# A change to a kernel

A Trainium2 kernel in raw Bass. Each change is traced through the code before it is run; then its result is given, and at the end why.

## The kernel

This version passes the check below. Parts that the changes do not touch are left out, as marked.

~~~python
import concourse.bass as bass
from concourse import mybir
from contextlib import ExitStack
F32 = mybir.dt.float32
I32 = mybir.dt.int32
ALU = mybir.AluOpType
ACT = mybir.ActivationFunctionType
AXX = mybir.AxisListType.X
class Chain:
    def __init__(self, eng, sem):
        self.eng, self.sem, self.n, self.passed = eng, sem, 0, 0
    def mark(self, ins):
        ins.then_inc(self.sem, 1)
        self.n += 1
        return self.n
    def need(self, n):
        self.eng.wait_ge(self.sem, self.passed + n)
        self.eng.nop(nofuse=True)
    def step(self, ins):
        self.need(self.mark(ins))
def wait(eng, sem, value):
    if isinstance(value, int) and value <= 0:
        return
    eng.wait_ge(sem, value)
    eng.nop(nofuse=True)
LAG = 5
def over_groups(eng, groups, body, chain=None, per_pass=0):
    pairs = (groups - LAG) // 2
    assert LAG + 2 * pairs == groups
    for i in range(LAG):
        body(i, i % 2, i // 2)
    n = chain.n if chain else 0
    with eng.Fori(0, pairs) as k:
        if chain:
            chain.passed = k * per_pass
        body(k * 2 + LAG, LAG % 2, k + LAG // 2)
        body(k * 2 + LAG + 1, (LAG + 1) % 2, k + (LAG + 1) // 2)
    if chain:
        assert chain.n - n == per_pass, chain.n - n
        chain.n, chain.passed = n + pairs * per_pass, 0
    for i in range(groups, groups + LAG):
        body(i, i % 2, i // 2)
def gnn(nc, x, src, dst, edge_attr, edge_w, edge_w2, W, b, deg_coeff, coeff_param, scale_param,
        We1, be1, We2, be2, Wn1, bn1, Wn2, bn2, out):
    N, F = x.shape
    E, EF = edge_attr.shape
    P = 128
    T = -(-E // P)
    G = 4
    GROUPS = T // G
    assert T == GROUPS * G
    FULL = E // T
    REST = E - FULL * T
    assert FULL == P - 1
    TRASH = N
    R = 8
    CH = P * R
    HALF = GROUPS
    B_STEP = -(-(N - CH - HALF * CH) // (HALF - 1))
    B0 = N - CH - (HALF - 1) * B_STEP
    assert B0 <= HALF * CH and B_STEP <= CH
    EPS_LN, EPS_SIM = 1e-5, 1e-8
    ZR = -(-(N + P) // (GROUPS * P)) * P
    sums = nc.dram_tensor("prop_sums", [GROUPS * ZR, F], F32, kind="Internal").ap()
    aggs = nc.dram_tensor("message_sums", [GROUPS * ZR, F], F32, kind="Internal").ap()
    src_rows = nc.dram_tensor("src_rows", [1 + T, P], F32, kind="Internal").ap()
    ctx = ExitStack()
    with ctx:
        def sb(name, shape, dt=F32):
            return ctx.enter_context(nc.sbuf_tensor(name, shape, dt))
        def ps(name):
            return ctx.enter_context(nc.psum_tensor(name, [P, 512], F32))
        def sem(name):
            return ctx.enter_context(nc.semaphore(name))
        ident = sb("ident", [P, P])
        lower = sb("lower", [P, P])
        ones = sb("ones", [1, P])
        no_src = sb("no_src", [1, P])
        lane = sb("lane", [P, 1])
        wt = sb("wt", [P, 9, P])
        w2x = sb("w2x", [P, F])
        wmean = sb("wmean", [P, 1])
        w2c = sb("w2c", [P, F])
        w2z = sb("w2z", [P, F])
        wh_w = sb("wh_w", [P, P])
        wc_w = sb("wc_w", [P, F])
        z_w = sb("z_w", [P, P])
        n2_w = sb("n2_w", [P, P])
        brow = sb("brow", [P, F])
        brow_c = sb("brow_c", [P, F])
        zrow = sb("zrow", [P, F])
        be2_row = sb("be2_row", [P, F])
        bn2_row = sb("bn2_row", [P, F])
        bn2_c = sb("bn2_c", [P, F])
        zrow8 = sb("zrow8", [1, R, F])
        n2row8 = sb("n2row8", [1, R, F])
        rmean = sb("rmean", [P, 3])
        be1_col = sb("be1_col", [F, 1])
        bn1_col = sb("bn1_col", [P, 1])
        par = sb("par", [P, 6])
        pe_ = sb("par_e", [P, 8])
        cs = sb("cs", [P, 3])
        src_i = sb("src_i", [P, T], I32)
        dst_i = sb("dst_i", [P, T], I32)
        src_f = sb("src_f", [P, T])
        dst_f = sb("dst_f", [P, T])
        base = sb("base", [P, T])
        ew = sb("ew", [P, T])
        ew2 = sb("ew2", [P, T])
        tmp_a = sb("tmp_a", [P, T])
        tmp_b = sb("tmp_b", [P, T])
        gat_idx = sb("gat_idx", [P, T + 2 * G, 2], I32)
        off_trash = sb("off_trash", [P, T])
        sct_idx = sb("sct_idx", [P, T], I32)
        ef = sb("ef", [P, T, EF])
        srct = sb("srct", [P, 2, P])
        y_all = sb("y_all", [P, T, 2 * F])
        stage = y_all[:, 0:9, :]
        gi = [sb(f"gi{q}", [P, G, 2], I32) for q in range(2)]
        si = [sb(f"si{q}", [P, G], I32) for q in range(2)]
        xg = [sb(f"xg{q}", [P, G, 2 * F]) for q in range(2)]
        xt = sb("xt", [P, G * P])
        efg = sb("efg", [P, P])
        eft = sb("eft", [P, P])
        ht = sb("ht", [F, G * P])
        srcb = sb("srcb", [P, G, P])
        same = [sb(f"same{q}", [P, G, P]) for q in range(2)]
        before = sb("before", [P, G, P])
# ... lines 129 to 141 left out
        NE = 2 * G
# ... lines 143 to 155 left out
        zero = sb("zero", [P, ZR // P * F])
# ... lines 157 to 160 left out
        sums_zero = sem("sums_zero"); aggs_zero = sem("aggs_zero"); ef_in = sem("ef_in")
        wt_ps = sem("wt_ps"); wt_set = sem("wt_set"); weights_set = sem("weights_set")
        srct_ps = sem("srct_ps"); srct_set = sem("srct_set"); src_rows_out = sem("src_rows_out")
        exps = sem("exps"); exp_in = sem("exp_in"); idx_set = sem("idx_set"); src_f_set = sem("src_f_set")
# ... lines 165 to 170 left out
        a_gi = sem("a_gi"); a_xg = [sem("a_xg0"), sem("a_xg1")]
# ... lines 172 to 185 left out
        def min_int(a, b):
            return min(a, b) if isinstance(a, int) else a
        def live(i):
            return not isinstance(i, int) or 0 <= i < GROUPS
        def grp(i):
            return bass.ds(i * G, G)
        def per_edge(a):
            return a[0:FULL * T].rearrange("(p t) -> p t", t=T), a[FULL * T:E].rearrange("(a t) -> a t", a=1)
        def row(a, n=P):
            return a.rearrange("(a f) -> a f", a=1).to_broadcast([n, a.shape[0]])
        N_EDGE = 8
        N_WEIGHT = 22
        block = ctx.enter_context(nc.Block())
        @block.sync
        def _(sp):
            sp.wait_ge(pads_set, 1)
            for a, t in ((src, src_i), (dst, dst_i), (edge_w, ew), (edge_w2, ew2)):
                whole, rest = per_edge(a)
                sp.dma_start(t[0:FULL, :], whole).then_inc(edges_in, 16)
                sp.dma_start(t[FULL:P, 0:REST], rest).then_inc(edges_in, 16)
            sp.dma_start(par[:, 0:3], row(coeff_param)).then_inc(params_in, 16)
            sp.dma_start(par[:, 3:4], row(scale_param)).then_inc(params_in, 16)
            sp.dma_start(par[:, 4:6], row(deg_coeff)).then_inc(params_in, 16)
            loads = [(w2x[0:F, :], W), (w2x[F:P, :], W), (stage[0:F, 0, :], We1[:, 0:P])]
            loads += [(stage[0:F, 1 + j, EF * j:EF * (j + 1)], We1[:, P:P + EF]) for j in range(G)]
            loads += [(stage[0:F, 5, 0:F], We2), (stage[0:F, 6, :], Wn1),
                      (stage[0:F, 7, 0:F], Wn1[:, 0:F]), (stage[F:P, 7, F:P], Wn1[:, 0:F]),
                      (stage[0:F, 8, 0:F], Wn2), (stage[F:P, 8, F:P], Wn2),
                      (brow[:, :], row(b)), (be2_row[:, :], row(be2)), (bn2_row[:, :], row(bn2)),
                      (be1_col[:, :], be1.rearrange("(f a) -> f a", a=1)),
                      (bn1_col[0:F, :], bn1.rearrange("(f a) -> f a", a=1)),
                      (bn1_col[F:P, :], bn1.rearrange("(f a) -> f a", a=1))]
            sp.wait_ge(zero_set, 2)
            for to, of in loads:
                sp.dma_start(to, of).then_inc(weights_in, 16)
            assert len(loads) == N_WEIGHT - 3
            sp.dma_start(sums.rearrange("(c p r) f -> p c (r f)", p=P, c=GROUPS),
                         zero[:, :].unsqueeze(1).to_broadcast([P, GROUPS, ZR // P * F])).then_inc(sums_zero, 16)
            sp.dma_start(ef[0:FULL, :, :], edge_attr[0:FULL * T, :].rearrange("(p t) f -> p t f", t=T)).then_inc(ef_in, 16)
            sp.dma_start(ef[FULL:P, 0:REST, :], edge_attr[FULL * T:E, :].rearrange("(a t) f -> a t f", a=1)).then_inc(ef_in, 16)
            sp.wait_ge(srct_set, 1)
            sp.dma_start(src_rows[0:1, :], no_src[:, :]).then_inc(src_rows_out, 16)
            sp.dma_start(src_rows[1:1 + P, :], srct[:, 0, :]).then_inc(src_rows_out, 16)
            sp.dma_start(src_rows[1 + P:1 + T, :], srct[0:T - P, 1, :]).then_inc(src_rows_out, 16)
            sp.wait_ge(src_rows_out, 48)
            def chunk(a, r0):
                return a[bass.ds(r0, CH), :].rearrange("(p r) f -> p (r f)", r=R)
            def load_srcb(row0, sem_in):
                sp.dma_start(srcb[:, :, :].rearrange("p g e -> p (g e)"),
                             src_rows[bass.ds(row0, G), :].rearrange("(a g) e -> a (g e)", a=1)
                             .to_broadcast([P, G * P])).then_inc(sem_in, 16)
            def load_chunk(i, d0, row_of):
                if live(i):
                    wait(sp, xd_t, i + d0)
                    sp.dma_start(xd[:, :], chunk(x, row_of(i))).then_inc(xd_in, 16)
            def store_chunk(i, d0, row_of):
                if live(i - 5):
                    wait(sp, od_set, i - 5 + d0 + 1)
                    wait(sp, od_out, (i - 5 + d0) * 16)
                    sp.dma_start(chunk(out, row_of(i - 5)), od[:, :]).then_inc(od_out, 16)
            def body_a(i, q, h):
                load_chunk(i, 0, lambda n: n * CH)
                if live(i - 1):
                    wait(sp, a_same, i - 1)
                    load_srcb((i - 1) * G + 1, a_srcb)
                store_chunk(i, 0, lambda n: n * CH)
                if live(i):
                    sp.dma_start(aggs[bass.ds(i * ZR, ZR), :].rearrange("(p r) f -> p (r f)", p=P), zero[:, :])\
                      .then_inc(aggs_zero, 16)
            def body_b(i, q, h):
                load_chunk(i, HALF, lambda n: n * B_STEP + B0)
                if live(i - 2):
                    wait(sp, b_same, i - 2)
                    load_srcb((i - 2) * G + 1, b_srcb)
                store_chunk(i, HALF, lambda n: n * B_STEP + B0)
            def body_c(i, q, h):
                if live(i):
                    wait(sp, c_eq, i)
                    load_srcb(i * G, c_srcb)
# ... lines 265 to 269 left out
            sp.wait_ge(od_out, 16 * 2 * HALF)
        @block.gpsimd
        def _(pool):
            ch = Chain(pool, pool_chain)
            ch.step(nc.gpsimd.memset(ident[:, :], 0.0))
            ch.step(nc.gpsimd.affine_select(out=ident[:, :], in_=ident[:, :], compare_op=ALU.not_equal, fill=1.0,
                                            base=0, pattern=[[-1, P]], channel_multiplier=1))
            ch.step(nc.gpsimd.memset(lower[:, :], 1.0))
            ch.step(nc.gpsimd.affine_select(out=lower[:, :], in_=lower[:, :], compare_op=ALU.is_gt, fill=0.0,
                                            base=0, pattern=[[-1, P]], channel_multiplier=1))
            ch.step(nc.gpsimd.iota(lane[:, :], pattern=[[0, 1]], base=N, channel_multiplier=1,
                                   allow_small_or_imprecise_dtypes=True))
            ch.step(nc.gpsimd.memset(no_src[:, :], -1.0))
            nc.gpsimd.memset(ones[:, :], 1.0).then_inc(consts_set, 1)
            def gather(to, table, index, done):
                nc.gpsimd.indirect_dma_start(to, None, table, bass.IndirectOffsetOnAxis(ap=index, axis=0))\
                    .then_inc(done, 16)
            def add(table, q, j, tile, acc):
                wait(pool, acc, tile * 16)
                nc.gpsimd.indirect_dma_start(table, bass.IndirectOffsetOnAxis(ap=si[q][:, j:j + 1], axis=0),
                                             sm[q][:, j, :], None, compute_op=ALU.add).then_inc(acc, 16)
            def gather_both(table, q, j, done):
                gather(xg[q][:, j, 0:F], table, gi[q][:, j, 0:1], done[q])
                gather(xg[q][:, j, F:2 * F], table, gi[q][:, j, 1:2], done[q])
            def body_a(i, q, h):
                if live(i):
                    wait(pool, a_gi, i + 1)
                    wait(pool, a_xt_ps, i - 1)
                if live(i - 5):
                    wait(pool, a_sum, i - 5 + 1)
                for j in range(G):
                    if live(i):
                        gather_both(x, q, j, a_xg)
                    if live(i - 5):
                        add(sums, 1 - q, j, (i - 5) * G + j, a_acc)
                if isinstance(i, int) and i == 4:
                    pool.wait_ge(sums_zero, 16)
            over_groups(pool, GROUPS, body_a)
            pool.wait_ge(a_acc, 16 * T)
            def body_b(i, q, h):
                if live(i):
                    wait(pool, b_gi, i + 1)
                    wait(pool, b_v, i - 1)
                if live(i - 5):
                    wait(pool, b_sum, i - 5 + 1)
                for j in range(G):
                    if live(i):
                        gather_both(sums, q, j, b_pg)
                    if live(i - 5):
                        add(aggs, 1 - q, j, (i - 5) * G + j, b_acc)
                if isinstance(i, int) and i == 4:
                    pool.wait_ge(aggs_zero, 16 * GROUPS)
            over_groups(pool, GROUPS, body_b)
            pool.wait_ge(b_acc, 16 * T)
            def body_c(i, q, h):
                if live(i):
                    wait(pool, c_gi, i + 1)
                    wait(pool, c_xt_ps, i - 1)
                if live(i - 3):
                    wait(pool, c_out, i - 3 + 1)
                    wait(pool, c_idx, i - 3 + 1)
                for j in range(G):
                    if live(i):
                        gather(xg[q][:, j, F:2 * F], aggs, gi[q][:, j, 0:1], c_ag[q])
                    if live(i - 3):
                        wait(pool, c_sct[j % 2], ((i - 3) * (G // 2) + j // 2) * 16)
                        nc.gpsimd.indirect_dma_start(out, bass.IndirectOffsetOnAxis(ap=si[1 - q][:, j:j + 1], axis=0),
                                                     sm[1 - q][:, j, :], None, bounds_check=N - 1, oob_is_err=False)\
                            .then_inc(c_sct[j % 2], 16)
                if isinstance(i, int) and i == 2:
                    pool.wait_ge(od_out, 16 * 2 * HALF)
            over_groups(pool, GROUPS, body_c)
            for done in c_sct:
                pool.wait_ge(done, 16 * T // 2)
        @block.tensor
        def _(pe):
            mm, tr = nc.tensor.matmul, nc.tensor.transpose
            pe.wait_ge(consts_set, 1)
            pe.wait_ge(src_f_set, 1)
            tr(p_t[:, 0:P], src_f[:, 0:P], ident[:, :])
            tr(p_t[0:T - P, P:2 * P], src_f[:, P:T], ident[:, :]).then_inc(srct_ps, 1)
            pe.wait_ge(weights_in, 16 * (N_WEIGHT - 3))
            for k in range(9):
                last = tr((p_w, p_z, p_s)[k // 4][:, (k % 4) * P:(k % 4 + 1) * P], stage[:, k, :], ident[:, :])
            last.then_inc(wt_ps, 1)
            pe.wait_ge(weights_set, 2)
            def dense_in(d):
                wait(pe, xd_in, d * 16 + 16)
                wait(pe, xdt_set, d)
                for k in range(4):
                    last = tr(p_d[:, k * P:(k + 1) * P], xd[:, k * P:(k + 1) * P], ident[:, :])
                last.then_inc(xd_t, 1)
            def with_row(p, left, right, biases):
                for k in range(4):
                    s = slice(k * P, (k + 1) * P)
                    mm(p[:, s], left[:, s], right, start=True, stop=False)
                    last = mm(p[:, s], ones[:, :], biases[:, 2 * k:2 * k + 2, :].rearrange("a r f -> a (r f)"),
                              start=False, stop=True)
                return last
            def dense_z(d):
                wait(pe, xdt_set, d + 1)
                wait(pe, x1d_set, d)
                with_row(p_e, xdt, z_w[:, :], zrow8).then_inc(zd_ps, 1)
            def dense_t(d, q):
                wait(pe, x1d_set, d + 1)
                wait(pe, x1t_set, d)
                for k in range(4):
                    last = tr(p_x[:, k * P:(k + 1) * P], x1d[q][:, k * P:(k + 1) * P], ident[:, :])
                last.then_inc(x1d_t, 1)
            def dense_h(d):
                wait(pe, x1t_set, d + 1)
                mm(p_t[:, :], wt[:, 7, :], x1t[:, :], start=True, stop=True).then_inc(hd_ps, 1)
            def dense_o(d):
                wait(pe, hd_set, d + 1)
                wait(pe, vd_set, d)
                with_row(p_o, hd, n2_w[:, :], n2row8).then_inc(od_ps, 1)
            def group_sum(p, q, done):
                for j in range(G):
                    last = mm(p[:, j * F:(j + 1) * F], same[q][:, j, :], msg[:, j, :], start=True, stop=True)
                last.then_inc(done, 1)
            def body_a(i, q, h):
                d = i - 3
                if live(i):
# ... lines 393 to 395 left out
                    for j in range(G):
                        last = tr(p_t[:, j * P:(j + 1) * P], xg[q][:, j, :], ident[:, :])
                    last.then_inc(a_xt_ps, 1)
                if live(d):
                    wait(pe, a_sum, i - 3)
# ... lines 401 to 409 left out
                if live(i):
# ... lines 411 to 413 left out
                    for j in range(G):
# ... lines 415 to 417 left out
                        last = mm(p_s[:, j * F:(j + 1) * F], lhs, wc_w[:, :], start=True, stop=True)
                    last.then_inc(a_wh_ps, 1)
                if live(i - 1):
                    dense_z(i - 1)
                if live(d):
                    dense_o(d)
            def body_b(i, q, h):
                g, d = i - 2, i - 3 + HALF
                if live(g):
                    wait(pe, b_x1, g + 1)
                    wait(pe, hd_set, d)
                    for j in range(G):
                        tr(p_t[:, j * P:(j + 1) * P], x1e[:, j, :], ident[:, :])
                    wait(pe, b_ef, g + 1)
                    wait(pe, x1t_set, min_int(d, 2 * HALF))
                    tr(p_x[:, 0:P], efg[:, :], ident[:, :]).then_inc(b_xt_ps, 1)
                if live(i):
                    dense_in(i + HALF)
                if live(i - 3):
                    wait(pe, b_xt, min_int(g + 1, GROUPS))
                    dense_t(d, 1 - q)
                if live(g):
                    wait(pe, b_xt, g + 1)
                    wait(pe, b_h, g)
                    for j in range(G):
                        s = slice(j * P, (j + 1) * P)
                        mm(p_w[0:F, s], wt[:, 0, 0:F], xt[:, s], start=True, stop=False)
                        last = mm(p_w[0:F, s], wt[:, 1 + j, 0:F], eft[:, :], start=False, stop=True)
                    last.then_inc(b_h_ps, 1)
                if live(i - 3):
                    dense_h(d)
                if live(i - 1):
                    dense_z(i - 1 + HALF)
                if live(g):
                    wait(pe, b_h, g + 1)
                    wait(pe, b_m0, g)
                    for j in range(G):
                        last = mm(p_z[:, j * F:(j + 1) * F], ht[:, j * P:(j + 1) * P], wt[0:F, 5, 0:F],
                                  start=True, stop=True)
                    last.then_inc(b_m_ps, 1)
                if live(i - 3):
                    dense_o(d)
                    wait(pe, b_m, i - 3 + 1)
                    wait(pe, b_same, i - 3 + 1)
                    wait(pe, b_sum, i - 3)
                    group_sum(p_s, 1 - q, b_sum_ps)
            def body_c(i, q, h):
                if live(i):
# ... lines 466 to 468 left out
                    for j in range(G):
                        last = tr(p_t[:, j * P:(j + 1) * P], xg[q][:, j, :], ident[:, :])
                    last.then_inc(c_xt_ps, 1)
                    wait(pe, c_xt, i + 1)
                    wait(pe, c_h, i)
                    mm(p_w[0:F, :], wt[:, 6, 0:F], xt[:, :], start=True, stop=True).then_inc(c_h_ps, 1)
                    wait(pe, c_h, i + 1)
                    wait(pe, c_v, i)
                    for j in range(G):
                        last = mm(p_z[:, j * F:(j + 1) * F], ht[:, j * P:(j + 1) * P], n2_w[0:F, 0:F],
                                  start=True, stop=True)
                    last.then_inc(c_o_ps, 1)
            over_groups(pe, GROUPS, body_a)
            over_groups(pe, GROUPS, body_b)
            over_groups(pe, GROUPS, body_c)
        @block.scalar
        def _(act):
            A = nc.scalar.activation
            act.wait_ge(exp_in, 1)
            A(pe_[:, 0:4], pe_[:, 0:4], ACT.Exp)
            A(tmp_a[:, :], tmp_a[:, :], ACT.Exp).then_inc(exps, 1)
            act.wait_ge(exps, 1)
            A(pe_[:, 3:4], pe_[:, 3:4], ACT.Ln, bias=1.0)
            A(tmp_a[:, :], tmp_a[:, :], ACT.Ln, bias=1.0).then_inc(exps, 1)
            act.wait_ge(srct_ps, 1)
            nc.scalar.copy(srct[:, 0, :], p_t[:, 0:P])
            nc.scalar.copy(srct[0:T - P, 1, :], p_t[0:T - P, P:2 * P]).then_inc(srct_set, 1)
            act.wait_ge(wt_ps, 1)
            nc.scalar.copy(wt[:, 0:4, :].rearrange("p k f -> p (k f)"), p_w[:, :])
            nc.scalar.copy(wt[:, 4:8, :].rearrange("p k f -> p (k f)"), p_z[:, :])
            nc.scalar.copy(wt[:, 8, :], p_s[:, 0:P]).then_inc(wt_set, 1)
            act.wait_ge(wt_set, 1)
            nc.scalar.copy(ht[0:1, 0:1], be1_col[0:1, :]).then_inc(weights_set, 1)
            A(xt[0:1, 0:1], be1_col[0:1, :], ACT.Silu)
            def copy_gi(i, q, done):
                nc.scalar.copy(gi[q][:, :, :], gat_idx[:, grp(i), :]).then_inc(done, 1)
            def dense_xt(d):
                wait(act, xd_t, d + 1)
                wait(act, zd_ps, d)
                nc.scalar.copy(xdt[:, :], p_d[:, :]).then_inc(xdt_set, 1)
            def dense_sq(d):
                wait(act, zd_ps, d + 1)
                wait(act, var1_set, d)
                A(sqd[:, :], p_e[:, :], ACT.Square).then_inc(sqd_set, 1)
            def dense_x1t(d):
                wait(act, x1d_t, d + 1)
                wait(act, hd_ps, d)
                nc.scalar.copy(x1t[:, :], p_x[:, :]).then_inc(x1t_set, 1)
            def dense_silu(d):
                wait(act, hd_ps, d + 1)
                wait(act, od_ps, d)
                A(hd[:, :], p_t[:, :], ACT.Silu, bias=bn1_col[:, :]).then_inc(hd_set, 1)
            def dense_sqv(d):
                wait(act, vd_set, d + 1)
                wait(act, var2_set, d)
                A(sqv[:, :], vd[:, :], ACT.Square).then_inc(sqv_set, 1)
            def keep_sum(p, g, q, sum_ps, acc, done):
                wait(act, sum_ps, g + 1)
                wait(act, acc, (g - 1) * (16 * G))
                nc.scalar.copy(si[q][:, :], sct_idx[:, grp(g)])
                nc.scalar.copy(sm[q][:, :, :].rearrange("p g f -> p (g f)"), p[:, 0:G * F]).then_inc(done, 1)
            def body_a(i, q, h):
                if live(i):
                    wait(act, a_xt_ps, i + 1)
                    wait(act, a_wh_ps, i)
                    nc.scalar.copy(xt[:, :], p_t[:, :]).then_inc(a_xt, 1)
                    copy_gi(i + 2, q, a_gi)
                if live(i - 3):
# ... lines 537 to 551 left out
            def body_b(i, q, h):
                g = i - 2
                if live(i - 1):
                    wait(act, b_xt_ps, i - 1)
                    nc.scalar.copy(efg[:, :], ef[:, grp(i - 1), :].rearrange("p g f -> p (g f)")).then_inc(b_ef, 1)
                if live(g):
                    wait(act, b_xt_ps, g + 1)
                    wait(act, b_h_ps, g)
                    nc.scalar.copy(xt[:, :], p_t[:, :])
                    nc.scalar.copy(eft[:, :], p_x[:, 0:P]).then_inc(b_xt, 1)
                    nc.scalar.copy(y_all[:, grp(g), 0:F], x1e[:, :, 0:F]).then_inc(b_keep, 1)
                if live(i - 3):
                    dense_x1t(i - 3 + HALF)
                    wait(act, b_m0, i - 3 + 1)
                    wait(act, b_sum_ps, i - 3)
                    A(msg[:, :, :], prod[:, :, :], ACT.Silu).then_inc(b_m, 1)
                if live(g):
                    wait(act, b_h_ps, g + 1)
                    wait(act, b_m_ps, g)
                    A(ht[:, :], p_w[0:F, :], ACT.Silu, bias=be1_col[:, :]).then_inc(b_h, 1)
                if live(i - 3):
                    dense_silu(i - 3 + HALF)
                if live(i - 4):
                    dense_sqv(i - 4 + HALF)
                if live(i):
                    wait(act, b_v, i + 1)
                    wait(act, b_var, i)
                    A(sq[:, :, :], wh[:, :, :], ACT.Square).then_inc(b_sq, 1)
                    copy_gi(i + 2, q, b_gi)
                if live(i - 1):
                    dense_sq(i - 1 + HALF)
                if live(i):
                    dense_xt(i + HALF)
                if live(i - 3):
                    keep_sum(p_s, i - 3, 1 - q, b_sum_ps, b_acc, b_sum)
            def body_c(i, q, h):
                if live(i):
                    wait(act, c_xt_ps, i - 1)
                    nc.scalar.copy(xg[q][:, :, 0:F], y_all[:, grp(i), 0:F]).then_inc(c_x1, 1)
                if live(i - 1):
                    wait(act, c_v, i)
                    wait(act, c_var, i - 1)
                    A(sq[:, :, 0:F], wh[:, :, 0:F], ACT.Square).then_inc(c_sq, 1)
                if live(i):
                    wait(act, c_xt_ps, i + 1)
                    wait(act, c_h_ps, i)
                    nc.scalar.copy(xt[:, :], p_t[:, :]).then_inc(c_xt, 1)
                    wait(act, c_h_ps, i + 1)
                    wait(act, c_o_ps, i)
                    A(ht[:, :], p_w[0:F, :], ACT.Silu, bias=bn1_col[0:F, :]).then_inc(c_h, 1)
                    copy_gi(i + 2, q, c_gi)
            def first_gi(done):
                copy_gi(0, 0, done)
                copy_gi(1, 1, done)
            act.wait_ge(idx_set, 1)
            first_gi(a_gi)
            over_groups(act, GROUPS, body_a)
            act.wait_ge(a_acc, 16 * T)
            first_gi(b_gi)
            over_groups(act, GROUPS, body_b)
            act.wait_ge(b_acc, 16 * T)
            first_gi(c_gi)
            over_groups(act, GROUPS, body_c)
        @block.vector
        def _(dve):
            V = nc.vector
            TT, TS, STT = V.tensor_tensor, V.tensor_scalar, V.scalar_tensor_tensor
            V.memset(src_i[96:P, :], N + P - 1)
            V.memset(dst_i[96:P, :], 0)
            V.memset(ew[96:P, :], 0.0)
            V.memset(ew2[96:P, :], 0.0).then_inc(pads_set, 1)
            V.memset(ef[96:P, :, :], 0.0).then_inc(zero_set, 1)
            V.memset(zero[:, :], 0.0)
            V.memset(stage, 0.0).then_inc(zero_set, 1)
            ch = Chain(dve, dve_chain)
            ch.step(V.memset(wh_w[:, :], 0.0))
            ch.step(V.memset(z_w[:, :], 0.0))
            ch.step(V.memset(wc_w[:, :], 0.0))
            ch.step(V.memset(n2_w[:, :], 0.0))
            dve.wait_ge(consts_set, 1)
            dve.wait_ge(edges_in, 16 * N_EDGE)
            V.tensor_copy(src_f[:, :], src_i[:, :]).then_inc(src_f_set, 1)
            dve.wait_ge(src_f_set, 1)
            ch.step(V.tensor_copy(dst_f[:, :], dst_i[:, :]))
            V.memset(gat_idx[:, T:T + 2 * G, :], 0)
            TS(gat_idx[:, 0:T, 0], src_f[:, :], float(N - 1), None, ALU.min)
            TS(gat_idx[:, 0:T, 1], dst_f[:, :], float(N - 1), None, ALU.min).then_inc(idx_set, 1)
            ch.step(TS(off_trash[:, :], src_f[:, :], lane[:, :], None, ALU.subtract))
            dve.wait_ge(params_in, 48)
            ch.step(TS(ew2[:, :], ew2[:, :], par[:, 4:5], par[:, 5:6], ALU.mult, ALU.add))
            ch.step(TS(tmp_b[:, :], ew2[:, :], -1.0, None, ALU.mult))
            ch.step(TT(tmp_a[:, :], ew2[:, :], tmp_b[:, :], ALU.min))
            ch.step(V.tensor_reduce(pe_[:, 4:5], par[:, 0:3], AXX, ALU.max))
            ch.step(TS(pe_[:, 0:3], par[:, 0:3], pe_[:, 4:5], None, ALU.subtract))
            ch.step(TS(pe_[:, 5:6], par[:, 3:4], -1.0, None, ALU.mult))
            TT(pe_[:, 3:4], pe_[:, 5:6], par[:, 3:4], ALU.min).then_inc(exp_in, 1)
            dve.wait_ge(exps, 2)
            ch.step(STT(tmp_b[:, :], ew2[:, :], 0.0, tmp_a[:, :], ALU.max, ALU.add))
            ch.step(TT(base[:, :], tmp_b[:, :], ew[:, :], ALU.mult))
            ch.step(TT(tmp_b[:, :], src_f[:, :], dst_f[:, :], ALU.not_equal))
            ch.step(TT(base[:, :], base[:, :], tmp_b[:, :], ALU.mult))
            ch.step(STT(pe_[:, 6:7], par[:, 3:4], 0.0, pe_[:, 3:4], ALU.max, ALU.add))
            ch.step(V.tensor_reduce(pe_[:, 5:6], pe_[:, 0:3], AXX, ALU.add))
            ch.step(V.reciprocal(pe_[:, 7:8], pe_[:, 5:6]))
            ch.step(TS(cs[:, :], pe_[:, 0:3], pe_[:, 7:8], pe_[:, 6:7], ALU.mult, ALU.mult))
            dve.wait_ge(weights_in, 16 * (N_WEIGHT - 3))
            def centre(to, of, mean):
                ch.step(V.tensor_reduce(mean, of, AXX, ALU.add))
                ch.step(TS(mean, mean, 1.0 / F, None, ALU.mult))
                ch.step(TS(to, of, mean, None, ALU.subtract))
            centre(w2c[:, :], w2x[:, :], wmean[:, :])
            centre(brow_c[:, :], brow[:, :], rmean[:, 0:1])
            centre(bn2_c[:, :], bn2_row[:, :], rmean[:, 1:2])
            ch.step(TS(zrow[:, :], brow_c[:, :], cs[:, 2:3], None, ALU.mult))
            for r in range(R):
                V.tensor_copy(zrow8[:, r, :], zrow[0:1, :])
                ch.step(V.tensor_copy(n2row8[:, r, :], bn2_c[0:1, :]))
            ch.step(TT(w2z[:, :], ident[:, 0:F], ident[:, F:P], ALU.add))
            ch.step(TS(w2z[:, :], w2z[:, :], -1.0 / F, None, ALU.add))
            ch.step(STT(w2z[:, :], w2c[:, :], cs[:, 2:3], w2z[:, :], ALU.mult, ALU.add))
            for lo, hi in ((0, F), (F, P)):
                V.tensor_copy(wh_w[lo:hi, lo:hi], w2x[lo:hi, :])
                ch.step(V.tensor_copy(z_w[lo:hi, lo:hi], w2z[lo:hi, :]))
            ch.step(V.tensor_copy(wc_w[F:P, :], w2c[F:P, :]))
            dve.wait_ge(wt_set, 1)
            for lo, hi in ((0, F), (F, P)):
                centre(n2_w[lo:hi, lo:hi], wt[lo:hi, 8, lo:hi], rmean[lo:hi, 2:3])
            V.tensor_copy(rmean[:, 2:3], rmean[:, 1:2]).then_inc(weights_set, 1)
            dve.wait_ge(weights_set, 2)
            dve.wait_ge(ef_in, 32)
            def r8(a):
                return a[:, :].rearrange("p (r f) -> p r f", f=F)
            V1, V2 = slice(NE, NE + R), slice(NE + R, NE + 2 * R)
            def bc(a, n):
                return a.unsqueeze(2).to_broadcast([P, a.shape[1], n])
            def rsqrt_step(ch, k):
                if k:
                    ch.need(ch.root)
                y, v, w = ry[:, :], rv[:, :], rw[:, :]
# ... lines 691 to 696 left out
                elif k % 3 == 0:
                    ins = STT(w, w, -0.5, v, ALU.mult, ALU.mult)
                else:
                    ins = STT(y, w, 1.5, y, ALU.add, ALU.mult)
                ch.root = ch.mark(ins)
            ROOT_STEPS = 11
            def dense_x1(d, q):
                wait(dve, vd_set, d - 1)
                TT(r8(x1d[q]), r8(p_e), bc(ry[:, V1], F), ALU.mult).then_inc(x1d_set, 1)
            def dense_out(d):
                wait(dve, od_out, d * 16)
                TT(r8(od), r8(vd), bc(ry[:, V2], F), ALU.mult).then_inc(od_set, 1)
            def dense_v(d, q):
                wait(dve, od_ps, d + 1)
                wait(dve, od_set, d)
                TT(vd[:, :], p_o[:, :], x1d[q][:, :], ALU.add).then_inc(vd_set, 1)
            def dense_var1(d):
                wait(dve, sqd_set, d + 1)
                V.tensor_reduce(raw[:, V1], r8(sqd), AXX, ALU.add).then_inc(var1_set, 1)
            def dense_var2(d):
                wait(dve, sqv_set, d + 1)
                V.tensor_reduce(raw[:, V2], r8(sqv), AXX, ALU.add).then_inc(var2_set, 1)
            def same_src(i, q, srcb_in, done):
                wait(dve, srcb_in, i * 16 + 16)
                TT(same[q][:, :, :], srcb[:, :, :], src_f[:, grp(i)].unsqueeze(2).to_broadcast([P, G, P]),
                   ALU.is_equal).then_inc(done, 1)
            def halves(a):
                return a[:, :, :].rearrange("p g (h f) -> p (g h) f", f=F)
            def variances(ch, cols):
                return ch.mark(TS(rv[:, cols], raw[:, cols], 1.0 / F, EPS_LN, ALU.mult, ALU.add))
# ... lines 727 to 729 left out
            def body_a(i, q, h):
                roots = live(i - 2) or live(i - 5)
                new, old = live(i - 1), live(i - 2)
                def root(k):
                    if roots:
                        rsqrt_step(ch, k)
# ... lines 736 to 744 left out
                if new:
                    wait(dve, a_wh_ps, i)
                    wait(dve, a_sq, i - 1)
                    TT(halves(wh), r8(p_w), brow[:, :].unsqueeze(1).to_broadcast([P, R, F]), ALU.add).then_inc(a_wh, 1)
                root(2)
                if old:
# ... lines 751 to 758 left out
                if new:
                    TT(y_all[:, grp(i - 1), :].rearrange("p g (h f) -> p (g h) f", f=F), r8(p_z),
                       zrow[:, :].unsqueeze(1).to_broadcast([P, R, F]), ALU.add).then_inc(a_y, 1)
                root(5)
                if old:
# ... lines 764 to 784 left out
                if old:
                    ch.need(t)
                    TS(sct_idx[:, grp(i - 2)], cnt[:, :], lane[:, :], None, ALU.add).then_inc(a_idx, 1)
                root(10)
                if roots:
# ... lines 790 to 824 left out
            def body_b(i, q, h):
                roots = live(i - 1) or live(i - 5)
                def root(k):
                    if roots:
                        rsqrt_step(ch, k)
                if roots:
                    wait(dve, b_var, min_int(i, GROUPS))
                    wait(dve, var1_set, min_int(i - 1, GROUPS) + HALF)
                    wait(dve, var2_set, i - 4 + HALF)
                    ch.need(variances(ch, slice(0, NE + 2 * R)))
                root(0)
                if live(i - 3):
                    wait(dve, b_sum_ps, i - 4)
                    same_src(i - 3, 1 - q, b_srcb, b_same)
                root(1)
                if live(i - 3):
                    wait(dve, b_m_ps, i - 3 + 1)
                    wait(dve, b_m, i - 3)
                    TT(prod[:, :, :], p_z[:, 0:G * F].rearrange("p (g f) -> p g f", f=F),
                       be2_row[:, :].unsqueeze(1).to_broadcast([P, G, F]), ALU.add).then_inc(b_m0, 1)
                for k in range(2, ROOT_STEPS):
                    root(k)
                if roots:
                    ch.need(ch.root)
                if live(i - 1):
                    wait(dve, b_keep, i - 1)
                    wait(dve, b_xt_ps, i - 1)
                    TT(halves(x1e), halves(wh), bc(ry[:, 0:NE], F), ALU.mult).then_inc(b_x1, 1)
                if live(i - 5):
                    dense_out(i - 5 + HALF)
                if live(i - 4):
                    dense_v(i - 4 + HALF, q)
                if live(i - 2):
                    dense_x1(i - 2 + HALF, q)
                if live(i):
                    wait(dve, b_pg[q], (h + 1) * (32 * G))
                    wait(dve, b_x1, i)
                    TT(wh[:, :, :], y_all[:, grp(i), :], xg[q][:, :, :], ALU.add).then_inc(b_v, 1)
                if live(i - 4):
                    dense_var2(i - 4 + HALF)
                if live(i):
                    wait(dve, b_sq, i + 1)
                    V.tensor_reduce(raw[:, 0:NE], halves(sq), AXX, ALU.add).then_inc(b_var, 1)
                if live(i - 1):
                    dense_var1(i - 1 + HALF)
# ... lines 870 to 872 left out
            def body_c(i, q, h):
                if live(i - 1):
                    wait(dve, c_o_ps, i)
                    ch.step(TT(prod[:, :, :], p_z[:, 0:G * F].rearrange("p (g f) -> p g f", f=F),
                               bn2_c[:, :].unsqueeze(1).to_broadcast([P, G, F]), ALU.add))
                    TT(wh[:, :, 0:F], prod[:, :, :], y_all[:, grp(i - 1), 0:F], ALU.add).then_inc(c_v, 1)
                    wait(dve, c_srcb, i * 16)
                    TT(same[0][:, :, :], srcb[:, :, :], src_f[:, grp(i - 1)].unsqueeze(2).to_broadcast([P, G, P]),
# ... lines 881 to 892 left out
                    for done in c_sct:
                        wait(dve, done, (i - 2) * (8 * G))
                    TT(si[1 - q][:, :], cnt[:, :], sct_idx[:, grp(i - 1)], ALU.max).then_inc(c_idx, 1)
                    for k in range(3, ROOT_STEPS):
                        rsqrt_step(ch, k)
# ... lines 898 to 900 left out
_INS = ['x', 'src', 'dst', 'edge_attr_32', 'edge_weight', 'edge_weight_n2', 'L0_gnn_W', 'L0_gnn_b',
        'L0_gnn_deg_coeff', 'L0_gnn_coeff_param', 'L0_gnn_scale_param', 'L1_gnn_We1', 'L1_gnn_be1', 'L1_gnn_We2',
        'L1_gnn_be2', 'L1_gnn_Wn1', 'L1_gnn_bn1', 'L1_gnn_Wn2', 'L1_gnn_bn2']
_OUTS = [((100000, 64), 'float32')]
A_STEPS, B_STEPS, C_STEPS = 52, 24, 30
def kernel(**inputs):
# ... lines 907 to 912 left out
    for name in _INS:
        a = _np.ascontiguousarray(inputs[name])
        arrays[f"in_{name}_dram"] = a
        args.append(nc.dram_tensor(f"in_{name}_dram", a.shape, _mybir.dt.from_np(a.dtype), kind="ExternalInput").ap())
    for i, (shape, dtype) in enumerate(_OUTS):
        dt = _mybir.dt.from_np(_np.dtype(dtype))
        args.append(nc.dram_tensor(f"out_{i}_dram", shape, dt, kind="ExternalOutput").ap())
# ... lines 920 to 923 left out
~~~

## The check

Each version is built for the chip and then run in the instruction-level simulator with its race detector on. The run must end, and the outputs must be finite and agree with the reference within bounds. A version can fail by a data race, a semaphore race, a deadlock, NaN or inf, wrong values, a read of memory that it has not written, or a refusal by the build. The simulator fills memory that was never written with NaN and refuses most reads of bytes that still belong to an earlier tile.

## Change 1, to the kernel above

~~~diff
--- before.py
+++ after.py
@@ -3,6 +3,7 @@
 from contextlib import ExitStack
 F32 = mybir.dt.float32
 I32 = mybir.dt.int32
+BF16 = mybir.dt.bfloat16
 ALU = mybir.AluOpType
 ACT = mybir.ActivationFunctionType
 AXX = mybir.AxisListType.X
@@ -74,7 +75,6 @@
             return ctx.enter_context(nc.semaphore(name))
         ident = sb("ident", [P, P])
         lower = sb("lower", [P, P])
-        ones = sb("ones", [1, P])
         no_src = sb("no_src", [1, P])
         lane = sb("lane", [P, 1])
         wt = sb("wt", [P, 9, P])
@@ -92,13 +92,20 @@
         be2_row = sb("be2_row", [P, F])
         bn2_row = sb("bn2_row", [P, F])
         bn2_c = sb("bn2_c", [P, F])
-        zrow8 = sb("zrow8", [1, R, F])
-        n2row8 = sb("n2row8", [1, R, F])
+        PARTS = (0, 32, 64)
+        ones_b = sb("ones_b", [65, P], BF16)
+        zrow8 = sb("zrow8", [65, R, F], BF16)
+        n2row8 = sb("n2row8", [65, R, F], BF16)
+        part_b = sb("part_b", [P, F], BF16)
+        part = sb("part", [P, F])
+        left_z = sb("left_z", [P, F])
+        left_n = sb("left_n", [P, F])
         rmean = sb("rmean", [P, 3])
         be1_col = sb("be1_col", [F, 1])
         bn1_col = sb("bn1_col", [P, 1])
         par = sb("par", [P, 6])
         pe_ = sb("par_e", [P, 8])
+        warm = sb("warm", [1, 1])
         cs = sb("cs", [P, 3])
         src_i = sb("src_i", [P, T], I32)
         dst_i = sb("dst_i", [P, T], I32)
@@ -216,13 +223,18 @@
                       (bn1_col[0:F, :], bn1.rearrange("(f a) -> f a", a=1)),
                       (bn1_col[F:P, :], bn1.rearrange("(f a) -> f a", a=1))]
             sp.wait_ge(zero_set, 2)
-            for to, of in loads:
+            zeroed = []
+            def zero_sums(pieces):
+                for _ in range(min(pieces, GROUPS - len(zeroed))):
+                    c = len(zeroed)
+                    sp.dma_start(sums[c * ZR:(c + 1) * ZR, :].rearrange("(p r) f -> p (r f)", p=P), zero[:, :])\
+                        .then_inc(sums_zero, 16)
+                    zeroed.append(c)
+            for k, (to, of) in enumerate(loads):
                 sp.dma_start(to, of).then_inc(weights_in, 16)
+                if k % 3 == 0:
+                    zero_sums(1)
             assert len(loads) == N_WEIGHT - 3
-            sp.dma_start(sums.rearrange("(c p r) f -> p c (r f)", p=P, c=GROUPS),
-                         zero[:, :].unsqueeze(1).to_broadcast([P, GROUPS, ZR // P * F])).then_inc(sums_zero, 16)
-            sp.dma_start(ef[0:FULL, :, :], edge_attr[0:FULL * T, :].rearrange("(p t) f -> p t f", t=T)).then_inc(ef_in, 16)
-            sp.dma_start(ef[FULL:P, 0:REST, :], edge_attr[FULL * T:E, :].rearrange("(a t) f -> a t f", a=1)).then_inc(ef_in, 16)
             sp.wait_ge(srct_set, 1)
             sp.dma_start(src_rows[0:1, :], no_src[:, :]).then_inc(src_rows_out, 16)
             sp.dma_start(src_rows[1:1 + P, :], srct[:, 0, :]).then_inc(src_rows_out, 16)
@@ -249,9 +261,19 @@
                     wait(sp, a_same, i - 1)
                     load_srcb((i - 1) * G + 1, a_srcb)
                 store_chunk(i, 0, lambda n: n * CH)
-                if live(i):
-                    sp.dma_start(aggs[bass.ds(i * ZR, ZR), :].rearrange("(p r) f -> p (r f)", p=P), zero[:, :])\
+                if isinstance(i, int) and i < LAG:
+                    zero_sums(9)
+                else:
+                    sp.dma_start(aggs[bass.ds((i - LAG) * ZR, ZR), :].rearrange("(p r) f -> p (r f)", p=P), zero[:, :])\
                       .then_inc(aggs_zero, 16)
+                if isinstance(i, int) and i == LAG - 1:
+                    assert len(zeroed) == GROUPS
+                if isinstance(i, int) and i == GROUPS:
+                    sp.wait_ge(zero_set, 3)
+                    sp.dma_start(ef[0:FULL, :, :], edge_attr[0:FULL * T, :].rearrange("(p t) f -> p t f", t=T))\
+                      .then_inc(ef_in, 16)
+                    sp.dma_start(ef[FULL:P, 0:REST, :], edge_attr[FULL * T:E, :].rearrange("(a t) f -> a t f", a=1))\
+                      .then_inc(ef_in, 16)
             def body_b(i, q, h):
                 load_chunk(i, HALF, lambda n: n * B_STEP + B0)
                 if live(i - 2):
@@ -279,8 +301,7 @@
                                             base=0, pattern=[[-1, P]], channel_multiplier=1))
             ch.step(nc.gpsimd.iota(lane[:, :], pattern=[[0, 1]], base=N, channel_multiplier=1,
                                    allow_small_or_imprecise_dtypes=True))
-            ch.step(nc.gpsimd.memset(no_src[:, :], -1.0))
-            nc.gpsimd.memset(ones[:, :], 1.0).then_inc(consts_set, 1)
+            nc.gpsimd.memset(no_src[:, :], -1.0).then_inc(consts_set, 1)
             def gather(to, table, index, done):
                 nc.gpsimd.indirect_dma_start(to, None, table, bass.IndirectOffsetOnAxis(ap=index, axis=0))\
                     .then_inc(done, 16)
@@ -303,7 +324,7 @@
                     if live(i - 5):
                         add(sums, 1 - q, j, (i - 5) * G + j, a_acc)
                 if isinstance(i, int) and i == 4:
-                    pool.wait_ge(sums_zero, 16)
+                    pool.wait_ge(sums_zero, 16 * GROUPS)
             over_groups(pool, GROUPS, body_a)
             pool.wait_ge(a_acc, 16 * T)
             def body_b(i, q, h):
@@ -352,7 +373,8 @@
             for k in range(9):
                 last = tr((p_w, p_z, p_s)[k // 4][:, (k % 4) * P:(k % 4 + 1) * P], stage[:, k, :], ident[:, :])
             last.then_inc(wt_ps, 1)
-            pe.wait_ge(weights_set, 2)
+            pe.wait_ge(weights_set, 1)
+            pe.wait_ge(wt_set, 1)
             def dense_in(d):
                 wait(pe, xd_in, d * 16 + 16)
                 wait(pe, xdt_set, d)
@@ -360,11 +382,10 @@
                     last = tr(p_d[:, k * P:(k + 1) * P], xd[:, k * P:(k + 1) * P], ident[:, :])
                 last.then_inc(xd_t, 1)
             def with_row(p, left, right, biases):
+                mm(p[:, :], ones_b[:, :], biases[:, :, :].rearrange("a r f -> a (r f)"), start=True, stop=False)
                 for k in range(4):
                     s = slice(k * P, (k + 1) * P)
-                    mm(p[:, s], left[:, s], right, start=True, stop=False)
-                    last = mm(p[:, s], ones[:, :], biases[:, 2 * k:2 * k + 2, :].rearrange("a r f -> a (r f)"),
-                              start=False, stop=True)
+                    last = mm(p[:, s], left[:, s], right, start=False, stop=k == 3)
                 return last
             def dense_z(d):
                 wait(pe, xdt_set, d + 1)
@@ -484,12 +505,21 @@
         @block.scalar
         def _(act):
             A = nc.scalar.activation
+            def copy_gi(i, q, done):
+                nc.scalar.copy(gi[q][:, :, :], gat_idx[:, grp(i), :]).then_inc(done, 1)
+            def first_gi(done):
+                copy_gi(0, 0, done)
+                copy_gi(1, 1, done)
+            act.wait_ge(idx_set, 1)
+            first_gi(a_gi)
             act.wait_ge(exp_in, 1)
             A(pe_[:, 0:4], pe_[:, 0:4], ACT.Exp)
             A(tmp_a[:, :], tmp_a[:, :], ACT.Exp).then_inc(exps, 1)
             act.wait_ge(exps, 1)
             A(pe_[:, 3:4], pe_[:, 3:4], ACT.Ln, bias=1.0)
             A(tmp_a[:, :], tmp_a[:, :], ACT.Ln, bias=1.0).then_inc(exps, 1)
+            act.wait_ge(exps, 2)
+            A(warm[:, :], pe_[0:1, 3:4], ACT.Silu)
             act.wait_ge(srct_ps, 1)
             nc.scalar.copy(srct[:, 0, :], p_t[:, 0:P])
             nc.scalar.copy(srct[0:T - P, 1, :], p_t[0:T - P, P:2 * P]).then_inc(srct_set, 1)
@@ -497,11 +527,6 @@
             nc.scalar.copy(wt[:, 0:4, :].rearrange("p k f -> p (k f)"), p_w[:, :])
             nc.scalar.copy(wt[:, 4:8, :].rearrange("p k f -> p (k f)"), p_z[:, :])
             nc.scalar.copy(wt[:, 8, :], p_s[:, 0:P]).then_inc(wt_set, 1)
-            act.wait_ge(wt_set, 1)
-            nc.scalar.copy(ht[0:1, 0:1], be1_col[0:1, :]).then_inc(weights_set, 1)
-            A(xt[0:1, 0:1], be1_col[0:1, :], ACT.Silu)
-            def copy_gi(i, q, done):
-                nc.scalar.copy(gi[q][:, :, :], gat_idx[:, grp(i), :]).then_inc(done, 1)
             def dense_xt(d):
                 wait(act, xd_t, d + 1)
                 wait(act, zd_ps, d)
@@ -600,13 +625,9 @@
                     wait(act, c_o_ps, i)
                     A(ht[:, :], p_w[0:F, :], ACT.Silu, bias=bn1_col[0:F, :]).then_inc(c_h, 1)
                     copy_gi(i + 2, q, c_gi)
-            def first_gi(done):
-                copy_gi(0, 0, done)
-                copy_gi(1, 1, done)
-            act.wait_ge(idx_set, 1)
-            first_gi(a_gi)
             over_groups(act, GROUPS, body_a)
             act.wait_ge(a_acc, 16 * T)
+            act.wait_ge(ef_in, 32)
             first_gi(b_gi)
             over_groups(act, GROUPS, body_b)
             act.wait_ge(b_acc, 16 * T)
@@ -620,14 +641,16 @@
             V.memset(dst_i[96:P, :], 0)
             V.memset(ew[96:P, :], 0.0)
             V.memset(ew2[96:P, :], 0.0).then_inc(pads_set, 1)
-            V.memset(ef[96:P, :, :], 0.0).then_inc(zero_set, 1)
-            V.memset(zero[:, :], 0.0)
+            V.memset(zero[:, :], 0.0).then_inc(zero_set, 1)
             V.memset(stage, 0.0).then_inc(zero_set, 1)
             ch = Chain(dve, dve_chain)
             ch.step(V.memset(wh_w[:, :], 0.0))
             ch.step(V.memset(z_w[:, :], 0.0))
             ch.step(V.memset(wc_w[:, :], 0.0))
             ch.step(V.memset(n2_w[:, :], 0.0))
+            V.memset(ones_b[:, :], 1.0)
+            V.memset(zrow8[:, :, :], 0.0)
+            ch.step(V.memset(n2row8[:, :, :], 0.0))
             dve.wait_ge(consts_set, 1)
             dve.wait_ge(edges_in, 16 * N_EDGE)
             V.tensor_copy(src_f[:, :], src_i[:, :]).then_inc(src_f_set, 1)
@@ -663,9 +686,15 @@
             centre(brow_c[:, :], brow[:, :], rmean[:, 0:1])
             centre(bn2_c[:, :], bn2_row[:, :], rmean[:, 1:2])
             ch.step(TS(zrow[:, :], brow_c[:, :], cs[:, 2:3], None, ALU.mult))
-            for r in range(R):
-                V.tensor_copy(zrow8[:, r, :], zrow[0:1, :])
-                ch.step(V.tensor_copy(n2row8[:, r, :], bn2_c[0:1, :]))
+            for k, p0 in enumerate(PARTS):
+                for to, left in ((zrow8, left_z if k else zrow), (n2row8, left_n if k else bn2_c)):
+                    ch.step(V.tensor_copy(to[p0:p0 + 1, :, :],
+                                          left[p0:p0 + 1, :].unsqueeze(1).to_broadcast([1, R, F])))
+                    if k < 2:
+                        rest = left_z if to is zrow8 else left_n
+                        ch.step(V.tensor_copy(part_b[:, :], left[:, :]))
+                        ch.step(V.tensor_copy(part[:, :], part_b[:, :]))
+                        ch.step(TT(rest[:, :], left[:, :], part[:, :], ALU.subtract))
             ch.step(TT(w2z[:, :], ident[:, 0:F], ident[:, F:P], ALU.add))
             ch.step(TS(w2z[:, :], w2z[:, :], -1.0 / F, None, ALU.add))
             ch.step(STT(w2z[:, :], w2c[:, :], cs[:, 2:3], w2z[:, :], ALU.mult, ALU.add))
@@ -677,8 +706,8 @@
             for lo, hi in ((0, F), (F, P)):
                 centre(n2_w[lo:hi, lo:hi], wt[lo:hi, 8, lo:hi], rmean[lo:hi, 2:3])
             V.tensor_copy(rmean[:, 2:3], rmean[:, 1:2]).then_inc(weights_set, 1)
-            dve.wait_ge(weights_set, 2)
-            dve.wait_ge(ef_in, 32)
+            dve.wait_ge(weights_set, 1)
+            V.memset(ef[96:P, REST:T, :], 0.0).then_inc(zero_set, 1)
             def r8(a):
                 return a[:, :].rearrange("p (r f) -> p r f", f=F)
             V1, V2 = slice(NE, NE + R), slice(NE + R, NE + 2 * R)
~~~

### Trace

1. Hunks in order.
 - `BF16` is added; `ones` is dropped. `ones_b`, `zrow8` and `n2row8` become 65-partition BF16. `part_b`, `part`, `left_z`, `left_n`, `warm` are new.
 - SP: the `sums` zeroing is split into `zero_sums` pieces, the `ef` loads move to `i == GROUPS`, and the `aggs` zeroing shifts by LAG.
 - Pool: `consts_set` moves to the `no_src` memset; the `sums_zero` wait becomes `16 * GROUPS`.
 - PE: waits `weights_set` 1 and `wt_set` 1; `with_row` becomes one bf16 matmul plus four fp32 matmuls.
 - ACT: `first_gi(a_gi)` moves to the front, `warm` Silu is added, two scratch instructions go, and `ef_in` is waited before phase B.
 - DVE: `zero_set` increments change, three memsets are added, the bias is split in three, and a late `ef` memset is added.

2. Sizes. N = 100000, CH = 1024. The two assertions on B_STEP and B0 need about 2·GROUPS·1024 ≥ 100000, so GROUPS ≥ 49, and it is odd because of LAG. E is not printed; GROUPS = 49 gives T = 196, consistent with `src_f[:, P:T]` fitting a second block. ZR = ceil(100128/6272)·128 = 2048. `zero` is then [128, 1024].

3. Are all `sums` slices zeroed? There are 19 loads; `k % 3 == 0` holds for k = 0, 3, ..., 18, so 7 pieces. Trips 0 to 4 add up to 9 each: 7 + 9·4 = 43, and the fifth adds min(9, 6) = 6, total 49. The build assertion holds (it would for any GROUPS up to 52). Each piece covers c·2048 to (c+1)·2048 with the same (p r) layout as before. The total is 49·16 = 784, which is exactly Pool's `pool.wait_ge(sums_zero, 16 * GROUPS)`. Waiting for the sum of all increments leaves no partial-count ambiguity.

4. Could that wait deadlock? SP issues the last pieces at i = 4, after `xd_t` ≥ 4 and `a_same` ≥ 3. Pool blocks only at the end of its trip 4, with gathers 0 to 4 already issued. The first add is at i = 5. The `xd_t` increments come from PE transposes and `a_same` from `srcb` comparison; the printed lines of neither need an `add`. The DVE and PE parts of body_a are partly left out, so this is settled only for what is printed; the old Pool wait stood in the same place.

5. `aggs` zeroing. For i < 5 the first branch runs; the loop gives i = 5 to 48, hence slices 0 to 43; the tail i = 49 to 53 gives 44 to 48. That is 49 DMAs, matching `aggs_zero` 16·GROUPS. With a register i, `(i - LAG) * ZR` starts at 0 and stays in bounds. `else` is also taken in the tail, where `live(i)` is false, as needed.

6. `zero_set`. DVE increments it on `zero`, then on `stage`, then on late `ef`. SP waits 2 before any read of `zero` or write to `stage`. Could the third increment satisfy that wait? The `ef` memset follows DVE's wait on `weights_in`, whose increments come from SP after its wait. So no; both early increments are necessary for value 2.

7. `ef` coverage. The memset covers partitions 96 to 127, columns REST to T. SP waits `zero_set` 3, then loads partitions 0 to 126 in full and partition 127 columns 0 to REST. Overlap on 96 to 126 is ordered; partition 127's tail stays zero. Every element is written. The printed reader is ACT's `efg` copy in body_b, after `act.wait_ge(ef_in, 32)`. DVE's dropped `ef_in` wait guarded no printed DVE read of `ef`; DVE body_a is partly unseen.

8. `weights_set` had two increments, one from ACT behind `wt_set`. PE now waits `wt_set` directly, which covers ACT's reads of `p_w`, `p_z`, `p_s` and, earlier on ACT's FIFO, `p_t`. DVE's single increment covers `wh_w`, `z_w`, `n2_w` and the bias rows. ACT reads of `be1_col` follow `wt_ps`, which PE raises after `weights_in`. No wait asks for 2 any longer.

9. ACT front. `idx_set` is raised on the last `gat_idx` write, before DVE's `exp_in` section, so ACT's new first wait has no cycle. `gi0` and `gi1` are filled, and Pool may gather x early into `xg`, which nothing printed uses before. Refilling in `copy_gi(i + 2)` still follows `a_xt_ps`.

10. Does `warm` race? It reads `pe_[0:1, 3:4]` after `exps` 2, the increment of the later Ln. DVE afterwards writes only columns 5 to 7 of `pe_`. The value is a finite logarithm of one plus an exponential. Closed.

11. `consts_set` on `no_src`: the earlier Pool instructions all went through `ch.step`, and no `ones` reader remains. SP's read of `no_src` follows `srct_set`, which depends on PE's `consts_set` wait.

12. Bias split. `zrow` and `bn2_c` have equal rows on all partitions because their sources are row broadcasts. k = 0 writes partition 0, then rest = left − bf16(left). k = 1 writes partition 32 and subtracts again in place. k = 2 writes partition 64. Each step waits the chain, so no stale read or write arises. Start partitions are 0, 32, 64, input and output in the same quadrant. Three bf16 parts carry roughly fp32 accuracy. The memsets of the 65 rows are earlier, and `n2row8`'s chained completion comes after those of the FIFO-earlier memsets. Rows between are zero, not NaN.

13. `with_row`. `ones_b` [65, 128] against [65, 512] bf16 is K = 65, M = 128, N = 512: output 512 fp32 = 2048 bytes, one bank. Both operands are bf16. Is the accumulation sound? The Trainium skill's PSUM page says a first matmul with the start flag clears the bank's bits and sets those it writes; later ones without it add where set. All 512 columns are set, and four 128-column fp32 matmuls each add once. The Trainium skill's PSUM page also says the last flag has no observable effect, so `stop=k == 3` loses nothing on chip. `dense_z` waits `x1d_set` d and `dense_o` waits `vd_set` d before the first whole-bank write, so the previous tile's readers are done: DVE's `x1d` follows the variance from ACT's square.

14. Space: removed 512 + 2048 bytes net for `ones` and the halved rows, added 256 + 128 + 768 plus `warm`: the total shrinks.

15. Weighing. No fault follows from the printed code. The riskiest new access is the whole-bank bf16 start matmul followed by slice accumulation, closed by `start=False` on all slices and the waits before it; next is the late `ef` load, closed by `sp.wait_ge(zero_set, 3)` and `act.wait_ge(ef_in, 32)`. The forecast is a pass, with residual doubt in unseen body_a lines and group bookkeeping.

Verdict before the run: it passes the check (chance of passing: 87 in 100).

### Result

The version passed the check.

## Why change 1 passed

A near version failed with a data race:

~~~text
RaceCondition: Single-core race (core 0)
WRITE(xt) without proper synchronization with prior op WRITE(xt) which is Activation instruction #13, but this WRITE is only synchronized with Activation instructions through #12.
Prior Instruction I-3003 : ACT Activation out=[dt.float32@xt_set:[[512, 1], [1, 1]]] in=[dt.float32@be1_col_set:[[1, 1], [1, 1]], 0, 1, 0] func=ActivationFunctionType.Silu 
Current Instruction I-3006 : ACT TensorCopy out=[dt.float32@xt_set:[[512, 128], [1, 512]]] in=[dt.float32@p_t_set:[[512, 128], [1, 512]]]  update:S[a_xt]++1
~~~

From that version to this one:

~~~diff
--- before.py
+++ after.py
@@ -106,4 +106,5 @@
         par = sb("par", [P, 6])
         pe_ = sb("par_e", [P, 8])
+        warm = sb("warm", [1, 1])
         cs = sb("cs", [P, 3])
         src_i = sb("src_i", [P, T], I32)
@@ -373,5 +374,6 @@
                 last = tr((p_w, p_z, p_s)[k // 4][:, (k % 4) * P:(k % 4 + 1) * P], stage[:, k, :], ident[:, :])
             last.then_inc(wt_ps, 1)
-            pe.wait_ge(weights_set, 2)
+            pe.wait_ge(weights_set, 1)
+            pe.wait_ge(wt_set, 1)
             def dense_in(d):
                 wait(pe, xd_in, d * 16 + 16)
@@ -384,5 +386,5 @@
                 for k in range(4):
                     s = slice(k * P, (k + 1) * P)
-                    last = mm(p[:, s], left[:, s], right, start=False, stop=True)
+                    last = mm(p[:, s], left[:, s], right, start=False, stop=k == 3)
                 return last
             def dense_z(d):
@@ -517,4 +519,6 @@
             A(pe_[:, 3:4], pe_[:, 3:4], ACT.Ln, bias=1.0)
             A(tmp_a[:, :], tmp_a[:, :], ACT.Ln, bias=1.0).then_inc(exps, 1)
+            act.wait_ge(exps, 2)
+            A(warm[:, :], pe_[0:1, 3:4], ACT.Silu)
             act.wait_ge(srct_ps, 1)
             nc.scalar.copy(srct[:, 0, :], p_t[:, 0:P])
@@ -524,7 +528,4 @@
             nc.scalar.copy(wt[:, 4:8, :].rearrange("p k f -> p (k f)"), p_z[:, :])
             nc.scalar.copy(wt[:, 8, :], p_s[:, 0:P]).then_inc(wt_set, 1)
-            act.wait_ge(wt_set, 1)
-            nc.scalar.copy(ht[0:1, 0:1], be1_col[0:1, :]).then_inc(weights_set, 1)
-            A(xt[0:1, 0:1], be1_col[0:1, :], ACT.Silu)
             def dense_xt(d):
                 wait(act, xd_t, d + 1)
@@ -706,5 +707,5 @@
                 centre(n2_w[lo:hi, lo:hi], wt[lo:hi, 8, lo:hi], rmean[lo:hi, 2:3])
             V.tensor_copy(rmean[:, 2:3], rmean[:, 1:2]).then_inc(weights_set, 1)
-            dve.wait_ge(weights_set, 2)
+            dve.wait_ge(weights_set, 1)
             V.memset(ef[96:P, REST:T, :], 0.0).then_inc(zero_set, 1)
             def r8(a):
~~~

The place where it could most easily have broken is the table-warming Silu on ACT. In the near version `A(xt[0:1, 0:1], be1_col[0:1, :], ACT.Silu)` writes a scratch element of `xt` and increments nothing. The first group then runs `nc.scalar.copy(xt[:, :], p_t[:, :])`. The message names this pair: I-3006 writes `xt` over I-3003, instruction #13, while being synchronized with Activation only through #12. ACT's queue order does not count as completion for the checker.

In the kernel before the change the same Silu stood ahead of `first_gi(a_gi)`: after it, on ACT, came the two `copy_gi` copies with `a_gi` increments. Pool waits on `a_gi`, gathers, PE transposes, and ACT waits on `a_xt_ps`, so that chain likely covered the earlier Silu. The change moves `first_gi(a_gi)` to the front, and no later ACT increment follows the Silu before the copy.

This version removes the write: `A(warm[:, :], pe_[0:1, 3:4], ACT.Silu)` writes `warm`, which no printed line touches otherwise, and its input is ordered by `act.wait_ge(exps, 2)`. The rule for ACT, a same-engine overwrite needs a semaphore path or an explicit drain, is in line with the message; the Trainium skill says that ScalarE's queue is strict FIFO, and reports stale reads only for read-after-write.

On a chip. No chip run of this version is shown, and a pass in the simulator leaves that open.

The trace in hindsight. The forecast was right. Step 8 with step 10 decided it: the `weights_set` count and the new `warm` operand. Step 10 checked the input of `warm` but not its output; step 9 did not note that moving `first_gi` removes an increment after the scratch Silu.

Step 14 is right that "the total shrinks". Per partition, removed are 512 + 2048 + 2048 = 4608 bytes; added are 256 + 1024 + 1024 + 128 + 768 + 4 = 3204, so the total does shrink, by 1404, and "removed 512 + 2048 bytes net" and "added 256 + 128 + 768" are consistent with 2560 and 1152 plus 4: the conclusion stands, no value is wrong.

Steps 4 and 7 rested partly on left-out body_a lines; the pass settles both for the simulator.

To carry over. When a priming instruction writes scratch space in a live buffer, check which later increment on its engine orders it before the next write, and recheck when instructions carrying increments move ahead of it.
